# A change to a kernel

A Trainium2 kernel in raw Bass. Each change is traced through the code before it is run; then its result is given, and at the end why.

## The inputs

From the reference program:

~~~python
kernel_name = 'mk_macaron_d1_jaxref_r8_44e826'
~~~

The reference program's inputs, by name, type and shape:

~~~text
L0_attn_x: float32 [1, 2048, 128]
L0_attn_Wq: float32 [128, 128]
L0_attn_bq: float32 [128]
L0_attn_Wk: float32 [128, 128]
L0_attn_bk: float32 [128]
L0_attn_Wv: float32 [128, 128]
L0_attn_bv: float32 [128]
L0_attn_Wo: float32 [128, 128]
L0_attn_bo: float32 [128]
L0_ffn_ln1_w: float32 [128]
L0_ffn_ln2_w: float32 [128]
L0_ffn_wq: float32 [128, 128]
L0_ffn_wk: float32 [128, 64]
L0_ffn_wv: float32 [128, 64]
L0_ffn_wo: float32 [128, 128]
L0_ffn_router_w: float32 [128, 8]
L0_ffn_w_gate: float32 [8, 128, 448]
L0_ffn_w_up: float32 [8, 128, 448]
L0_ffn_w_down: float32 [8, 448, 128]
~~~

## The kernel

This version passes the check below. Parts that the changes do not touch are left out, as marked.

~~~python
import numpy as np
import concourse.bass as bass
from concourse import mybir
F32 = mybir.dt.float32
BF16 = mybir.dt.bfloat16
I32 = mybir.dt.int32
ALU = mybir.AluOpType
ACT = mybir.ActivationFunctionType
AX = mybir.AxisListType
T, D = 2048, 128
TT = T // 128
H, HD = 16, 8
HPG = 4
NG = H // HPG
# ... lines 15 to 22 stand in the diff
SCALE = float(1.0 / np.sqrt(np.float32(HD)))
MASKED = -1e30
ONES = float(np.array([0x3F803F80], np.uint32).view(np.float32)[0])
LN_EPS, RMS_EPS = 1e-5, 1e-6
W_Q, W_QR, W_K, W_KR, W_V = range(5)
V_LN1, V_BV, V_BO, V_LN2 = range(4)
# ... lines 29 to 35 stand in the diff
XR, OR = 8, 4
def core_schedule():
    chunks = []
    for g in range(NG):
        chunks += [(g, c) for c in range(NC)]
    todo = []
# ... lines 42 to 50 stand in the diff
    hop = 215.0
    pe = dve = act = 0.0
    banks = [0.0] * MB
    turn = done = 0
    split_due, late, ready = [], [], {}
    operands = [0.0, 0.0] + [float("inf")] * (NG - 2)
    def run_late(bank):
        nonlocal pe, dve
        kind, j, at = late.pop(0)
        pe = max(pe, at, banks[bank]) + (900 if kind == "project" else 450)
        dve = max(dve, pe + hop) + {"normalise": 500, "turn": 650, "project": 2600}[kind]
        banks[bank] = dve + hop - (2000 if kind == "project" else 0)
        events.append((kind, j))
        c = j if kind != "normalise" else chunks[j][1]
        if kind == "normalise" and chunks[j][0] == NG - 1:
            late.insert(0, ("turn", c, dve + hop))
        elif kind == "turn":
            late.insert(0, ("project", c, dve + hop))
    def fill(until, now, limit=0.0):
        nonlocal pe, dve, turn, done
        forced = until is not None
        bank = turn % MB
        limit = max(limit, pe)
        if split_due and (max(split_due[0][1], banks[bank]) <= limit or
# ... lines 75 to 96 stand in the diff
            if final:
                dve += 180
                split_due.append((j, dve + hop))
        turn += 1
        return True
    def main(start, length, now):
        nonlocal pe
        while fill(None, now, start) and pe < start:
            pass
# ... lines 106 to 111 stand in the diff
            g, c = chunks[j]
# ... lines 113 to 124 stand in the diff
                    operands[g + 1] = pe + 25000
        if s:
# ... lines 127 to 138 stand in the diff
        turn += 1
    return chunks, events, pe
def macaron_kernel(nc, x_in, w5, b4, vecs, wo_w, rope, router, w_gate, w_up, w_down, out):
    def sb(name, shape, dt=F32):
        return nc.alloc_sbuf_tensor(name, shape, dt)
# ... lines 144 to 151 stand in the diff
    onat = sb("onat", [128, TT, D])
    arena = sb("arena", [128, 11 * CH])
    hn = onat
    def tmp(n):
        return arena[:, n * CH:(n + 1) * CH]
    otf = sb("otf", [128, 2, CH])
    rec = sb("rec", [128, 2, CH])
    w5s = otf[:, :, :].rearrange("p a t -> p (a t)")[:, 0:5 * D].rearrange("p (w d) -> p w d", w=5)
# ... lines 160 to 166 left out
    pay = arena[:, 0:TOPK * TT * ROW].rearrange("p (k t c) -> p k t c", k=TOPK, c=ROW)
    xr0 = TOPK * TT * ROW
    xring = arena[:, xr0:xr0 + XR * ROW].rearrange("p (b c) -> p b c", b=XR)
# ... lines 170 to 177 left out
    before = sb("before", [128, E, E])
    inti = sb("inti", [128, NSLOT + TT], I32)
    rw = sb("rw", [128, NSLOT * E])
    cnt = sb("cnt", [128, 4, E])
    posf = sb("posf", [128, TOPK, TT])
    posi = sb("posi", [128, TOPK, TT], I32)
# ... lines 184 to 191 stand in the diff
    mv = sb("mv", [128, TT, 2])
    rst = sb("rst", [128, 4, TT])
# ... lines 194 to 200 stand in the diff
    ps = nc.alloc_psum_tensor("ps", [128, 8, CH], F32)
    pflat = probs[:, :, :, :].rearrange("p a h t -> p (a h t)")
    sgb = [pflat[:, i * CH:i * CH + M] for i in (0, 1)]
    acb = [pflat[:, i * CH:i * CH + M] for i in (2, 3)]
    atb = [pflat[0:MR, i * CH:(i + 1) * CH].rearrange("p (c t) -> p c t", c=MC) for i in (4, 5)]
    qsplit = nc.dram_tensor("qsplit", [3, 128, T], BF16, kind="Internal").ap()
    ksplit = nc.dram_tensor("ksplit", [5, 128, T], BF16, kind="Internal").ap()
    guard = nc.dram_tensor("guard", [MD, 3, 16, 128], BF16, kind="Internal").ap()
    sent = nc.dram_tensor("sent", [NSLOT * 128, ROW], F32, kind="Internal").ap()
    results = nc.dram_tensor("results", [TOPK * T, D], F32, kind="Internal").ap()
    weights_loaded = nc.alloc_semaphore("weights_loaded")
    sems = []
    def sem(name):
        s = nc.alloc_semaphore(name)
        sems.append(s)
        return s
    x_loaded = sem("x_loaded")
    const_ready = sem("const_ready")
    dve_s = sem("dve_s")
    pool_s = sem("pool_s")
# ... lines 221 to 230 left out
    part1_ready = sem("part1_ready")
    part2_ready = sem("part2_ready")
    values_projected = sem("values_projected")
# ... lines 234 to 240 stand in the diff
    scores_ready = sem("scores_ready")
    probs_ready = sem("probs_ready")
    masked = sem("masked")
    values_weighted = sem("values_weighted")
    filler_ready = sem("filler_ready")
    filler_used = sem("filler_used")
    maxima_ready = sem("maxima_ready")
    guard_split = sem("guard_split")
    guard_ready = [sem(f"guard_ready{k}") for k in range(MD)]
    guard_stored = [sem(f"guard_stored{k}") for k in range(MD)]
    output_copied = sem("output_copied")
# ... lines 252 to 278 left out
    results_loaded = [sem(f"results_loaded{c}") for c in range(NC)]
# ... lines 280 to 283 left out
    chunks, events, _ = core_schedule()
    def group_end(g):
        return HPG * sum(TPC * (c + 1) for gg, c in chunks if gg <= g)
    pbuf = [arena[:, 8 * CH:11 * CH][:, k * 3 * CH // 2:(k + 1) * 3 * CH // 2] for k in (0, 1)]
    pbuf.append(rec[:, :, :].rearrange("p a t -> p (a t)")[:, 0:3 * CH // 2])
    def parts(i):
        return pbuf[i % PB].bitcast(BF16).rearrange("p (l t) -> p l t", l=3)
    def stored(i):
        return sum(32 if k % 2 else 16 for k in range(i % PB, i + 1, PB))
# ... lines 293 to 308 stand in the diff
            sp.dma_start(xs[:, :, :], x_in.rearrange("(t p) d -> p t d", p=128)).then_inc(x_loaded, 16)
# ... lines 310 to 320 stand in the diff
            pool.iota(inti[:, NSLOT:], pattern=[[128, TT]], base=0, channel_multiplier=0).then_inc(pool_s, 1)
            pool.iota(rowid[:, :, :], pattern=[[T, TOPK], [128, TT]], base=0, channel_multiplier=1).then_inc(pool_s, 1)
            pool.memset(padrow[:, :], 0.0).then_inc(pool_s, 1)
            pool.memset(below[:, :], 0.0).then_inc(pool_s, 1)
            pool.memset(ones[:, :], 1.0).then_inc(pool_s, 1)
            pool.memset(before[:, :, :], 0.0).then_inc(pool_s, 1)
            pool.wait_ge(pool_s, n + 8)
            pool.iota(padrow[:, D + 1:D + 2].bitcast(I32), pattern=[[0, 1]], base=TOPK * T,
                      channel_multiplier=1).then_inc(const_ready, 1)
            pool.affine_select(out=below[:, :], in_=below[:, :], compare_op=ALU.is_ge, fill=1.0,
                               base=0, pattern=[[-1, 128]], channel_multiplier=1).then_inc(const_ready, 1)
            pool.affine_select(out=before[:, :, :], in_=before[:, :, :], compare_op=ALU.is_ge, fill=1.0,
# ... lines 333 to 349 stand in the diff
        with nc.Block() as block:
            @block.sync
            def _(sp):
# ... lines 353 to 357 left out
                sp.dma_start(wos[:, :], wo_w[one].rearrange("o p d -> (o p) d")).then_inc(params_loaded, 16)
                sp.dma_start(rtab, rope[one].rearrange("o p a t -> (o p) a t")).then_inc(params_loaded, 16)
                def load_first(c):
# ... lines 361 to 367 stand in the diff
                    sp.dma_start(qsplit[:, :, cols].rearrange("l p t -> p l t"), parts(2 * c)).then_inc(parts_stored[2 * c % PB], 16)
                    sp.wait_ge(part2_ready, 2 * c + 2)
                    sp.dma_start(ksplit[0:3, :, cols].rearrange("l p t -> p l t"),
                                 parts(2 * c + 1)).then_inc(parts_stored[(2 * c + 1) % PB], 16)
                    sp.dma_start(ksplit[3:5, :, cols].rearrange("l p t -> p l t"),
# ... lines 373 to 375 left out
                load_first(NC - 1)
                load_operands(sp, 1, slice(0, T), group_loaded[1])
# ... lines 378 to 380 left out
                for ev in events:
                    if ev[0] == "maxout":
                        j = ev[1]
# ... lines 384 to 394 stand in the diff
                                sp.dma_start(dst, src).then_inc(weights_loaded, 16)
                        elif j == BULK + len(bulk):
                            sp.dma_start(sent.rearrange("(j p) c -> p j c", p=128),
# ... lines 398 to 404 stand in the diff
            def _(dve):
                n = [0]
                def link(ins):
                    n[0] += 1
                    ins.then_inc(dve_s, 1)
                    dve.wait_ge(dve_s, n[0])
# ... lines 411 to 419 left out
                for t in range(TT):
                    ins = dve.tensor_scalar(x1[:, t, :], xs[:, t, :], mv[:, t, 0:1], rst[:, 0, t:t + 1],
                                            ALU.subtract, ALU.mult)
# ... lines 423 to 430 left out
                with dve.If(layer == 1):
                    dve.memset(rst[:, 3, :], 1.0).then_inc(dve_s, 1)
                with dve.If(layer != 1):
                    dve.tensor_copy(rst[:, 3, :], rst[:, 1, :]).then_inc(dve_s, 1)
                n[0] += 1
                dve.wait_ge(dve_s, n[0])
                dve.wait_ge(params_loaded, 80)
                def norms(c):
                    for t in range(TPC * c, TPC * (c + 1)):
                        ins = dve.tensor_scalar(x1[:, t, :], xs[:, t, :], mv[:, t, 0:1], rst[:, 0, t:t + 1],
                                                ALU.subtract, ALU.mult)
# ... lines 442 to 447 left out
                def remainder(i):
                    dve.wait_ge(part0_ready, i + 1)
                    dve.tensor_tensor(tmp(6 + i % 2), tmp(4 + i % 2), parts(i)[:, 0, :], ALU.subtract).then_inc(remainder_ready, 1)
                for c in range(NC):
                    cols = slice(c * CH, (c + 1) * CH)
                    for which in (0, 1):
# ... lines 454 to 456 left out
                        for k in (0, 1):
                            dve.wait_ge(projected, 2 * i + k + 1)
                            dve.scalar_tensor_tensor(tmp(2 * (i % 2) + k), ps[:, 2 + 2 * which + k, :],
                                                     b4s[:, 2 * which + k:2 * which + k + 1], rtab[:, k, cols],
# ... lines 461 to 465 left out
                    if c + 2 < NC:
                        norms(c + 2)
                    dve.wait_ge(values_projected, c + 1)
                    dve.tensor_tensor(vv[:, TPC * c:TPC * (c + 1), :, 0:HD],
                                      ps[:, 6 + c % 2, :].rearrange("p (t h d) -> p t h d", t=TPC, h=H),
                                      vbc[:, V_BV:V_BV + 1, :].rearrange("p o (h d) -> p o h d", h=H).broadcast_to(
                                          [128, TPC, H, HD]), ALU.add).then_inc(values_ready, 1)
                dve.wait_ge(part2_ready, 2 * NC - 2)
# ... lines 474 to 480 stand in the diff
                    n[0] += 1
                    ins.then_inc(dve_core_s, 1)
                    dve.wait_ge(dve_core_s, n[0])
# ... lines 484 to 498 stand in the diff
                            if j >= MD:
                                dve.wait_ge(guard_split, j - MD + 1)
                            dve.tensor_reduce(mx[:, j % MD, :], mpart[:, j % MD, :, :, 0:c + 1].rearrange("p h q c -> p (h q) c"), axis=AX.X,
                                              op=ALU.max, negate=True).then_inc(maxima_ready, 1)
# ... lines 503 to 516 stand in the diff
                        turned = ps[:, bank, :].rearrange("p (q h r) -> p q h r", q=TPC, r=32)
                        link(dve.reciprocal(rden[:, :, :, :], turned[:, :, :, HD:HD + 1]))
                        dve.tensor_tensor(
                            onat[:, TPC * c:TPC * (c + 1), 32 * g:32 * g + 32].rearrange("p q (h i) -> p q h i", i=HD),
                            turned[:, :, :, 0:HD], rden[:, :, :, :].broadcast_to([128, TPC, HPG, HD]),
                            ALU.mult).then_inc(filler_used, 1)
                        dve.wait_ge(filler_used, mi)
                        dve.engine_nop().then_inc(output_normalised, 1)
                    elif kind == "turn":
                        c = ev[1]
                        dve.tensor_copy(hT[:, c * CH:(c + 1) * CH], ps[:, bank, :]).then_inc(filler_used, 1)
                    elif kind == "project":
                        c = ev[1]
                        rows = slice(TPC * c, TPC * (c + 1))
                        y = rec[:, 0, :].rearrange("p (t d) -> p t d", d=D)
                        dve.tensor_tensor(y, ps[:, bank, :].rearrange("p (t d) -> p t d", d=D),
                                          vbc[:, V_BO:V_BO + 1, :].broadcast_to([128, TPC, D]),
                                          ALU.add).then_inc(filler_used, 1)
                        dve.wait_ge(filler_used, mi)
                        with dve.If(layer == 1):
                            dve.tensor_tensor(xs[:, rows, :], xs[:, rows, :], y, ALU.add).then_inc(residual_added, 1)
                        with dve.If(layer != 1):
                            dve.tensor_tensor(x1[:, rows, :], x1[:, rows, :], y, ALU.add).then_inc(residual_added, 1)
                        dve.wait_ge(residual_added, c + 1)
                        for k in range(TPC):
                            t = TPC * c + k
                            ins = dve.tensor_tensor_reduce(rec[:, 1, k * D:(k + 1) * D], x1[:, t, :], x1[:, t, :],
                                                           1.0, 0.0, ALU.mult, ALU.add, rst[:, 2, t:t + 1])
# ... lines 545 to 553 stand in the diff
                                       ALU.subtract).then_inc(part2_ready, 1)
                for i in range(2 * NC):
                    pool.wait_ge(terms_ready, 2 * i + 2)
# ... lines 557 to 561 left out
                        third(i - 1)
                third(2 * NC - 1)
# ... lines 564 to 581 stand in the diff
                act.activation(rst[:, 0, :], rst[:, 0, :], ACT.Sqrt).then_inc(roots_ready, 1)
                act.wait_ge(variance_ready, 2)
                act.activation(rst[:, 1, :], rst[:, 1, :], ACT.Sqrt).then_inc(roots_ready, 1)
                def second(i):
                    act.wait_ge(remainder_ready, i + 1)
                    act.activation(parts(i)[:, 1, :], tmp(6 + i % 2), ACT.Copy).then_inc(part1_ready, 1)
                def turned(c):
                    act.wait_ge(tokens_turned, c + 1)
                    act.activation(hT[:, c * CH:(c + 1) * CH], ps[:, c % 2, :], ACT.Copy).then_inc(tokens_copied, 1)
                turned(0)
                for c in range(NC):
                    if c + 1 < NC:
                        turned(c + 1)
                    for i in (2 * c, 2 * c + 1):
# ... lines 596 to 598 left out
                        act.activation(parts(i)[:, 0, :], tmp(4 + i % 2), ACT.Copy).then_inc(part0_ready, 1)
                        if i:
                            second(i - 1)
# ... lines 602 to 622 stand in the diff
                    for k in range(TPC):
                        t = TPC * c + k
# ... lines 625 to 627 left out
                        ins = pe.transpose(ps[:, c % 2, k * 128:(k + 1) * 128], hn[:, t, :], identf[:, :])
                    ins.then_inc(tokens_turned, 1)
                turn_tokens(0)
                for c in range(NC):
                    if c + 1 < NC:
# ... lines 633 to 635 left out
                    for w in range(4):
                        if c:
                            pe.wait_ge(terms_ready, 4 * (c - 1) + w + 1)
                        pe.matmul(ps[:, 2 + w, :], w5s[:, w, :], hT[:, c * CH:(c + 1) * CH],
# ... lines 640 to 642 left out
                    for k in range(TPC):
                        t = TPC * c + k
                        ins = pe.matmul(ps[:, 6 + c % 2, k * 128:(k + 1) * 128], hT[:, t * 128:(t + 1) * 128],
                                        w5s[:, W_V, :], start=True, stop=True)
                    ins.then_inc(values_projected, 1)
                pe.wait_ge(terms_ready, 4 * NC)
                pe.wait_ge(values_ready, NC)
                mi = 0
                pe.wait_ge(output_zeroed, 1)
# ... lines 652 to 677 stand in the diff
                        pe.wait_ge(maxima_ready, j + 1)
                        pe.transpose(ps[0:16, bank, 0:128], mx[:, j % MD, :], identf[:, :]).then_inc(filler_ready, 1)
                    elif kind == "normalise":
                        j = ev[1]
                        pe.wait_ge(output_copied, j + 1)
                        for k in range(TPC):
                            ins = pe.transpose(ps[:, bank, k * 128:(k + 1) * 128],
                                               otf[:, j % 2, k * 128:(k + 1) * 128], identf[:, :])
                        ins.then_inc(filler_ready, 1)
                        written = mi
                    elif kind == "turn":
                        c = ev[1]
                        pe.wait_ge(filler_used, written)
                        for k in range(TPC):
                            ins = pe.transpose(ps[:, bank, k * 128:(k + 1) * 128], onat[:, TPC * c + k, :], identf[:, :])
                        ins.then_inc(filler_ready, 1)
                        written = mi
                    elif kind == "project":
                        c = ev[1]
                        pe.wait_ge(filler_used, written)
                        for k in range(TPC):
                            t = TPC * c + k
                            ins = pe.matmul(ps[:, bank, k * 128:(k + 1) * 128], hT[:, t * 128:(t + 1) * 128],
# ... lines 701 to 720 stand in the diff
                        q0 = max(0, kt - TPC * c) * 128
# ... lines 722 to 731 stand in the diff
        with nc.Block() as block:
            @block.tensor
            def _(pe):
                with pe.If(layer != 1):
                    for c in range(NC):
                        if c >= 2:
                            pe.wait_ge(h2_copied, c - 1)
                        for k in range(TPC):
                            t = TPC * c + k
                            pe.wait_ge(h2_ready, t + 1)
                            ins = pe.transpose(ps[:, 4 + c % 2, k * 128:(k + 1) * 128], pay[:, 0, t, 0:D], identf[:, :])
                        ins.then_inc(h2_turned, 1)
                    pe.wait_ge(weights_loaded, 64)
                    for t in range(TT):
                        pe.wait_ge(h2_copied, t // TPC + 1)
                        ins = pe.matmul(ps[:, 6, t * E:(t + 1) * E], hT[:, t * 128:(t + 1) * 128], rts[:, :],
# ... lines 748 to 751 left out
                    pe.matmul(ps[:, 7, 0:TT * E], below[:, :], taken, start=True, stop=True)
                    pe.matmul(ps[:, 7, TT * E:2 * TT * E], ones[:, :], taken, start=True, stop=True).then_inc(ranks_ready, 1)
            @block.scalar
            def _(act):
                with act.If(layer != 1):
                    act.wait_ge(squares_ready, 1)
                    act.activation(rst[:, 2, :], rst[:, 2, :], ACT.Sqrt).then_inc(root_ready, 1)
                    for c in range(NC):
                        act.wait_ge(h2_turned, c + 1)
                        act.activation(hT[:, c * CH:(c + 1) * CH], ps[:, 4 + c % 2, :], ACT.Copy).then_inc(h2_copied, 1)
                    act.wait_ge(logits_shifted, 1)
                    act.activation(gw[:, 0, :, :], gw[:, 0, :, :], ACT.Exp).then_inc(logits_exp, 1)
            @block.vector
            def _(dve):
                with dve.If(layer != 1):
                    n = [0]
                    def link(ins):
                        n[0] += 1
                        ins.then_inc(dve_router_s, 1)
                        dve.wait_ge(dve_router_s, n[0])
# ... lines 772 to 778 left out
                    lg = ps[:, 6, 0:TT * E].rearrange("p (t e) -> p t e", e=E)
                    shape = [128, TT, E]
                    def wide(k):
                        return gs[:, k, :].rearrange("p (t o) -> p t o", o=1).broadcast_to(shape)
                    revb = rev[:, :].rearrange("p (o e) -> p o e", o=1).broadcast_to(shape)
                    link(dve.tensor_reduce(gs[:, 0, :], lg, axis=AX.X, op=ALU.max))
                    dve.tensor_tensor(gw[:, 0, :, :], lg, wide(0), ALU.subtract).then_inc(logits_shifted, 1)
# ... lines 786 to 789 left out
                    def pick(src, dst, peak, at):
                        link(dve.tensor_reduce(gs[:, peak, :], src, axis=AX.X, op=ALU.max))
                        link(dve.tensor_tensor(gw[:, 7, :, :], src, wide(peak), ALU.is_equal))
                        link(dve.tensor_tensor(gw[:, 7, :, :], gw[:, 7, :, :], revb, ALU.mult))
                        link(dve.tensor_reduce(gs[:, at, :], gw[:, 7, :, :], axis=AX.X, op=ALU.max))
                        link(dve.tensor_tensor(dst, revb, wide(at), ALU.is_equal))
# ... lines 796 to 805 left out
                    link(dve.tensor_copy(tot, ps[:, 7, TT * E:2 * TT * E].rearrange("p (t e) -> p t e", e=E)))
                    a, b = tot, 3
                    step = 1
                    while step < TT:
                        dst = gw[:, b, :, :]
                        dve.tensor_copy(dst[:, 0:step, :], a[:, 0:step, :])
                        link(dve.tensor_tensor(dst[:, step:TT, :], a[:, step:TT, :], a[:, 0:TT - step, :], ALU.add))
                        a, b = dst, 10 - b
                        step *= 2
# ... lines 815 to 840 left out
            def _(pool):
# ... lines 842 to 846 left out
        with nc.Block() as block:
            @block.gpsimd
            def _(pool):
# ... lines 850 to 866 left out
            def _(sp):
                with sp.If(layer != 1):
# ... lines 869 to 876 left out
                    for c in range(NC):
                        for k in range(TOPK):
                            rows = slice(k * T + c * CH, k * T + (c + 1) * CH)
# ... lines 880 to 883 left out
            def _(pe):
                def turn(u):
# ... lines 886 to 888 left out
                    pe.transpose(ps[:, 7, 0:128], xring[:, u % XR, 0:D], identf[:, :]).then_inc(tile_turned, 1)
# ... lines 890 to 925 left out
            def _(act):
                def copy_turned(u):
# ... lines 928 to 930 left out
                    act.activation(xt[:, u % 2, :], ps[:, 7, 0:128], ACT.Copy).then_inc(tile_copied, 1)
                with act.If(layer != 1):
                    copy_turned(0)
                    for i in range(NSLOT + 1):
                        if i + 1 < NSLOT:
                            copy_turned(i + 1)
                        if i < NSLOT:
# ... lines 938 to 940 left out
                            act.activation(sgb[i % 2], ps[:, 2 * (i % 2), 0:M], ACT.Silu).then_inc(silu_ready, 1)
                        if i:
# ... lines 943 to 946 left out
                            act.activation(atb[u % 2], ps[0:MR, 4 + u % 2, :].rearrange("p (c t) -> p c t", c=MC),
                                           ACT.Copy).then_inc(act_copied, 1)
            @block.vector
            def _(dve):
                with dve.If(layer != 1):
                    for i in range(NSLOT + 2):
                        if i < NSLOT:
# ... lines 954 to 958 left out
                            dve.scalar_tensor_tensor(acb[i % 2], sgb[i % 2], xring[:, i % XR, D:D + 1],
                                                     ps[:, 2 * (i % 2) + 1, 0:M], ALU.mult, ALU.mult).then_inc(act_ready, 1)
                        if i >= 2:
# ... lines 962 to 965 left out
                            dve.tensor_copy(obuf[:, u % OR, :], ps[:, 6, 0:D]).then_inc(out_copied, 1)
# ... lines 967 to 978 left out
    with nc.Block() as block:
        @block.sync
        def _(sp):
# ... lines 982 to 996 left out
def kernel(**inputs):
# ... lines 998 to 1004 left out
    def heads(w):
# ... lines 1006 to 1039 left out
~~~

## The check

Each version is built for the chip and then run in the instruction-level simulator with its race detector on. The run must end, and the outputs must be finite and agree with the reference within bounds. A version can fail by a data race, a semaphore race, a deadlock, NaN or inf, wrong values, a read of memory that it has not written, or a refusal by the build. The simulator fills memory that was never written with NaN and refuses most reads of bytes that still belong to an earlier tile.

## Change 1, to the kernel above

~~~diff
--- before.py
+++ after.py
@@ -15,8 +15,9 @@
 CH = 512
 NC = T // CH
 TPC = CH // 128
-KROWS = 96
-GUARD = 9 * HD
+NP = HPG // 2
+HALF = 64
+GUARD = HD
 E, M = 8, 448
 MC, MR = 4, 112
 NLAYER = 3
@@ -29,7 +30,8 @@
 TOPK = 2
 NSLOT = (TOPK * T + E * 127) // 128
 ROW = D + 2
-SB, MB = 3, 3
+SB, MB = 3, 2
+ACC = SB + 2 * MB
 BULK = 2 * NC
 PB = 3
 MD = 4
@@ -42,9 +44,9 @@
     for j, (g, c) in enumerate(chunks):
         units = []
         for qt in range(TPC):
-            units += [(j, qt, h, 1, kc) for h in range(HPG) for kc in range(c)]
-            some = min(HPG, TPC // (qt + 1))
-            units += [(j, qt, h, some, c) for h in range(0, HPG, some)]
+            units += [(j, qt, p, 1, kc) for p in range(NP) for kc in range(c)]
+            some = min(NP, TPC // (qt + 1))
+            units += [(j, qt, p, some, c) for p in range(0, NP, some)]
         todo += [("rowmax",) + u + (k == len(units) - 1,) for k, u in enumerate(units)]
     steps = [(j, kt) for j, (g, c) in enumerate(chunks) for kt in range(TPC * (c + 1))]
     events = []
@@ -75,22 +77,22 @@
                           forced and (done == len(todo) or todo[done][1] > until)):
             j, at = split_due.pop(0)
             pe = max(pe, banks[bank], at) + 220
-            dve = max(dve, pe + hop) + 1000
-            banks[bank] = dve - 400 + hop
-            ready[j] = dve + 5500
+            dve = max(dve, pe + hop) + 300
+            banks[bank] = dve + hop
+            ready[j] = dve + 7500
             events.append(("maxout", j))
         elif late and max(late[0][2], banks[bank]) <= limit:
             run_late(bank)
         else:
             if done == len(todo):
                 return False
-            _, j, qt, h, some, kc, final = todo[done]
+            _, j, qt, p, some, kc, final = todo[done]
             g, c = chunks[j]
             if not forced and (banks[bank] > limit or j > now + MD - 1 or operands[g] > limit):
                 return False
             width = min(CH, (TPC * c + qt + 1) * 128 - kc * CH) * some
-            pe = max(pe, banks[bank], operands[g]) + width / 2.4 + 3 + (56 * some if kc == c else 0)
-            dve = max(dve, pe + hop) + 65 + width * 1.04
+            pe = max(pe, banks[bank], operands[g]) + width / 2.4 + 6 + (112 * some if kc == c else 0)
+            dve = max(dve, pe + hop) + 65 + 2 * width * 1.04
             banks[bank] = dve + hop
             events.append(todo[done])
             done += 1
@@ -106,6 +108,7 @@
         pe = max(pe, start) + length
     exp_at = {}
     values_at = {}
+    acc_free = 0.0
     for s in range(len(steps) + 1):
         j, kt = steps[s] if s < len(steps) else (len(chunks), 0)
         if s < len(steps):
@@ -113,12 +116,13 @@
             while j not in ready:
                 fill(j, j)
             n = CH - max(0, kt - TPC * c) * 128
-            for h in range(HPG):
-                u = HPG * s + h
-                main(max(exp_at.get(u - SB, 0.0) + hop, ready[j]), n / 2.4 + 3, j)
-                act = max(act, pe + hop, values_at.get(s - 2, 0.0) + hop) + 52 + n * 0.83
-                exp_at[u] = act
-                events.append(("scores", s, j, kt, h))
+            for p in range(NP):
+                u = HPG * s + 2 * p
+                main(max(exp_at.get(u + 1 - SB, 0.0) + hop, ready[j]), 2 * n / 2.4 + 6, j)
+                for k in (0, 1):
+                    act = max(act, pe + hop, values_at.get(s - 2, 0.0) + hop) + 52 + n * 0.83
+                    exp_at[u + k] = act
+                events.append(("scores", s, j, kt, p))
             if s and g and (c, kt) == (1, 0):
                 events.append(("reload", g - 1))
                 if g + 1 < NG:
@@ -127,12 +131,13 @@
             pj, pk = steps[s - 1]
             n = CH - max(0, pk - TPC * chunks[pj][1]) * 128
             masking = 900 if pk >= TPC * chunks[pj][1] else 0
-            main(exp_at[HPG * s - 1] + hop + masking, 4 * n / 2.4 + 60, min(j, len(chunks) - 1))
+            main(max(exp_at[HPG * s - 1] + hop + masking, acc_free), 4 * n / 2.4 + 200, min(j, len(chunks) - 1))
             values_at[s - 1] = pe
             events.append(("values", s - 1, pj, pk))
             if pj != j:
                 events.append(("evacuate", pj))
                 act = max(act, pe + hop) + 480
+                acc_free = act + hop
                 late.append(("normalise", pj, act + hop))
     while late:
         run_late(turn % MB)
@@ -144,8 +149,10 @@
     xs = sb("xs", [128, TT, D])
     x1 = sb("x1", [128, TT, D])
     hT = sb("hT", [128, T])
-    qa = sb("qa", [128, 2, HPG, T], BF16)
-    ka = sb("ka", [128, 2, HPG, T], BF16)
+    qa = sb("qa", [128, 2, NP, T], BF16)
+    ka = sb("ka", [128, 2, NP, T], BF16)
+    qx = sb("qx", [128, 2, NP, T], BF16)
+    kx = sb("kx", [128, 2, NP, T], BF16)
     vv = sb("vv", [128, TT, H, HD + 1])
     probs = sb("probs", [128, 2, HPG, CH])
     rtab = probs[:, :, :, :].rearrange("p a h t -> p a (h t)")
@@ -184,8 +191,8 @@
     etf = sb("etf", [128, NSLOT])
     eti = sb("eti", [128, NSLOT], I32)
     identf = sb("identf", [128, 128])
-    identb = sb("identb", [128, 128], BF16)
-    mask_rows = sb("mask_rows", [128, 128], BF16)
+    identb = sb("identb", [128, 2, 128], BF16)
+    mask_rows = sb("mask_rows", [128, 2, 128], BF16)
     revi = sb("revi", [128, E], mybir.dt.int32)
     rev = sb("rev", [128, E])
     stats = sb("stats", [128, TT, 6])
@@ -194,7 +201,8 @@
     mpart = sb("mpart", [128, MD, HPG, TPC, NC])
     mx = sb("mx", [128, MD, 16])
     m3 = arena[0:16, CH:CH + MD * 3 * 64].bitcast(BF16).rearrange("p (j l t) -> p j l t", j=MD, l=3)
-    mr = arena[0:16, 0:128]
+    mraw = arena[0:16, 0:MD * 128].rearrange("p (j t) -> p j t", j=MD)
+    mr = arena[0:16, 2 * CH:2 * CH + 128]
     rden = sb("rden", [128, TPC, HPG, 1])
     gw = rec[:, :, :].rearrange("p a (b t e) -> p (a b) t e", t=TT, e=E)
     gs = sb("gs", [128, 6, TT])
@@ -234,7 +242,8 @@
     values_ready = sem("values_ready")
     parts_stored = [sem(f"parts_stored{k}") for k in range(PB)]
     params_loaded = sem("params_loaded")
-    guard_zeroed = sem("guard_zeroed")
+    maxima_copied = sem("maxima_copied")
+    maxima_parts = sem("maxima_parts")
     output_zeroed = sem("output_zeroed")
     chunk_loaded = [sem(f"chunk_loaded{c}") for c in range(NC)]
     group_loaded = [sem(f"group_loaded{g}") for g in range(NG)]
@@ -293,16 +302,20 @@
     def masks_to(j, kt):
         return TPC * j + kt - TPC * chunks[j][1] + 1
     def load_operands(sp, g, cols, done):
-        b, heads, rows = g % 2, slice(g * HPG, (g + 1) * HPG), 3 * HD
-        for r in range(3):
-            for src, at, dst in ((qsplit, 0, qa), (ksplit, r * HD, ka)):
-                sp.dma_start(dst[r * rows:(r + 1) * rows, b, :, cols],
-                             src.rearrange("l (i h) t -> (l i) h t", h=H)[at:at + rows, heads, cols]
-                             ).then_inc(done, 16)
-    def guard_rows(b):
-        return qa[64:96, b, :, :].rearrange("p h t -> p (h t)").bitcast(F32)
-    def key_guard(b):
-        return ka[64:96, b, :, :].rearrange("p h t -> p (h t)").bitcast(F32)
+        b, rows = g % 2, 3 * HD
+        qs = qsplit.rearrange("l (i g p o) t -> (l i) g o p t", g=NG, o=2, p=NP)[:, g]
+        ks = ksplit.rearrange("l (i g p o) t -> (l i) g o p t", g=NG, o=2, p=NP)[:, g]
+        for o in (0, 1):
+            at = HALF * o
+            for r, n in ((0, rows), (1, rows), (2, HALF - 2 * rows)):
+                first = (r + 1) % 3 * HD
+                sp.dma_start(qa[at + r * rows:at + r * rows + n, b, :, cols], qs[0:n, o, :, cols]).then_inc(done, 16)
+                sp.dma_start(ka[at + r * rows:at + r * rows + n, b, :, cols],
+                             ks[first:first + n, o, :, cols]).then_inc(done, 16)
+            sp.dma_start(qx[at:at + HD, b, :, cols], qs[2 * HD:3 * HD, o, :, cols]).then_inc(done, 16)
+            sp.dma_start(kx[at:at + HD, b, :, cols], ks[2 * HD:3 * HD, o, :, cols]).then_inc(done, 16)
+    def words(t):
+        return t[:, :, :, :].rearrange("p b h t -> p (b h t)").bitcast(F32)
     with nc.Block() as block:
         @block.sync
         def _(sp):
@@ -310,11 +323,11 @@
             sp.wait_ge(x_loaded, 16)
         @block.gpsimd
         def _(pool):
-            pool.memset(key_guard(1), ONES).then_inc(pool_s, 1)
+            pool.memset(words(qx), 0.0).then_inc(pool_s, 1)
             pool.wait_ge(pool_s, 1)
             n = 1
-            for tile, value in ((identf, 0.0), (identb, 0.0), (mask_rows, 0.0)):
-                pool.memset(tile[:, :], value).then_inc(pool_s, 1)
+            for tile, value in ((identf[:, :], 0.0), (identb[:, :, :], 0.0), (mask_rows[:, :, :], 0.0)):
+                pool.memset(tile, value).then_inc(pool_s, 1)
                 n += 1
             pool.iota(revi[:, :], pattern=[[-1, E]], base=E, channel_multiplier=0).then_inc(pool_s, 1)
             pool.iota(inti[:, 0:NSLOT], pattern=[[1, NSLOT]], base=0, channel_multiplier=0).then_inc(pool_s, 1)
@@ -333,17 +346,26 @@
                                base=0, pattern=[[-1, E], [1, E]], channel_multiplier=0).then_inc(const_ready, 1)
             pool.tensor_copy(jstep[:, :], inti[:, 0:NSLOT]).then_inc(const_ready, 1)
             pool.tensor_copy(kstep[:, :], inti[:, NSLOT:]).then_inc(const_ready, 1)
-            for tile in (identf, identb):
-                pool.affine_select(out=tile[:, :], in_=tile[:, :], compare_op=ALU.not_equal, fill=1.0,
-                                   base=0, pattern=[[-1, 128]], channel_multiplier=1).then_inc(const_ready, 1)
-            pool.affine_select(out=mask_rows[:, :], in_=mask_rows[:, :], compare_op=ALU.is_ge, fill=MASKED,
+            pool.affine_select(out=identf[:, :], in_=identf[:, :], compare_op=ALU.not_equal, fill=1.0,
                                base=0, pattern=[[-1, 128]], channel_multiplier=1).then_inc(const_ready, 1)
+            def select(t, op, fill, base, step, channel):
+                pool.affine_select(out=t, in_=t, compare_op=op, fill=fill, base=base, pattern=[[step, t.shape[-1]]],
+                                   channel_multiplier=channel).then_inc(const_ready, 1)
+            select(identb[:, 0, :], ALU.not_equal, 1.0, 0, -1, 1)
+            select(identb[:, 1, HALF:128], ALU.not_equal, 1.0, 0, -1, 1)
+            select(identb[:, 1, 0:HALF], ALU.not_equal, 1.0, -HALF, -1, 1)
+            select(mask_rows[:, 0, :], ALU.is_ge, MASKED, 0, -1, 1)
+            select(mask_rows[:, 1, HALF:128], ALU.is_ge, MASKED, 0, -1, 1)
+            select(mask_rows[:, 1, 0:HALF], ALU.is_ge, MASKED, -HALF, -1, 1)
+            pool.wait_ge(const_ready, 12)
+            select(mask_rows[:, 1, HALF:128], ALU.is_ge, MASKED, HALF - 1, 0, -1)
+            select(mask_rows[:, 1, 0:HALF], ALU.is_ge, 0.0, -HALF, 0, 1)
             pool.tensor_copy(rev[:, :], revi[:, :]).then_inc(const_ready, 1)
-            pool.wait_ge(const_ready, 9)
+            pool.wait_ge(const_ready, 15)
         @block.vector
         def _(dve):
             dve.memset(vv[:, :, :, :], 1.0).then_inc(dve_s, 1)
-            dve.memset(key_guard(0), ONES).then_inc(dve_s, 1)
+            dve.memset(words(kx), ONES).then_inc(dve_s, 1)
             dve.wait_ge(dve_s, 2)
     nc.all_engine_barrier(sems_to_clear=all_sems)
     with nc.Fori(0, NLAYER) as layer:
@@ -361,7 +383,6 @@
                     for i in (2 * c, 2 * c + 1):
                         sp.wait_ge(parts_stored[i % PB], stored(i))
                     load_operands(sp, 0, slice(c * CH, (c + 1) * CH), chunk_loaded[c])
-                sp.wait_ge(guard_zeroed, 2)
                 for c in range(NC):
                     cols = slice(c * CH, (c + 1) * CH)
                     sp.wait_ge(part2_ready, 2 * c + 1)
@@ -384,11 +405,14 @@
                         g, c = chunks[j]
                         sp.wait_ge(guard_split, j + 1)
                         if j >= MD:
-                            sp.wait_ge(guard_ready[j % MD], 16 * (j // MD))
+                            sp.wait_ge(guard_ready[j % MD], 32 * (j // MD))
                         sp.dma_start(guard[j % MD].rearrange("l r t -> r l t"), m3[:, j % MD, :, :]).then_inc(guard_stored[j % MD], 16)
                         sp.wait_ge(guard_stored[j % MD], 16 * (j // MD + 1))
-                        sp.dma_start(qa[GUARD:GUARD + 3, g % 2, :, c * CH:(c + 1) * CH],
-                                     guard[j % MD].rearrange("l (h q) t -> l h (q t)", h=HPG)).then_inc(guard_ready[j % MD], 16)
+                        for o in (0, 1):
+                            at = HALF * o + GUARD
+                            sp.dma_start(qx[at:at + 3, g % 2, :, c * CH:(c + 1) * CH],
+                                         guard[j % MD].rearrange("l (p o q) t -> l o p (q t)", p=NP, o=2)[:, o]
+                                         ).then_inc(guard_ready[j % MD], 16)
                         if BULK <= j < BULK + len(bulk):
                             dst, src = bulk[j - BULK]
                             with sp.If(layer == 0):
@@ -398,7 +422,7 @@
                                          padrow[:, :].rearrange("p (o c) -> p o c", o=1).broadcast_to([128, NSLOT, ROW])
                                          ).then_inc(sent_reset, 16)
                     elif ev[0] == "reload" and ev[1] + 2 < NG:
-                        sp.wait_ge(guard_zeroed, ev[1] + 3)
+                        sp.wait_ge(scores_ready, group_end(ev[1]))
                         load_operands(sp, ev[1] + 2, slice(0, T), group_loaded[ev[1] + 2])
                 sp.wait_ge(sent_reset, 16)
             @block.vector
@@ -474,7 +498,7 @@
                 remainder(2 * NC - 1)
                 dve.wait_ge(rotated, 2 * NC)
                 dve.wait_ge(values_ready, NC)
-                dve.memset(ps[:, 6:8, :], 0.0).then_inc(output_zeroed, 1)
+                dve.memset(ps[:, ACC, :], 0.0).then_inc(output_zeroed, 1)
                 mi = 0
                 n = [0]
                 def link(ins):
@@ -484,15 +508,15 @@
                 for ev in events:
                     kind = ev[0]
                     if kind in ("rowmax", "maxout", "normalise", "turn", "project"):
-                        bank = SB + mi % MB
+                        bank = SB + 2 * (mi % MB)
                         mi += 1
                         dve.wait_ge(filler_ready, mi)
                     if kind == "rowmax":
-                        _, j, qt, h0, some, kc, final = ev
+                        _, j, qt, p, some, kc, final = ev
                         g, c = chunks[j]
                         w = min(CH, (TPC * c + qt + 1) * 128 - kc * CH)
-                        dve.tensor_reduce(mpart[:, j % MD, h0:h0 + some, qt, kc],
-                                          ps[:, bank, 0:some * w].rearrange("p (h w) -> p h w", h=some),
+                        dve.tensor_reduce(mpart[:, j % MD, 2 * p:2 * (p + some), qt, kc].rearrange("p (k o) -> p o k", o=2),
+                                          ps[:, bank:bank + 2, 0:some * w].rearrange("p o (k w) -> p o k w", k=some),
                                           axis=AX.X, op=ALU.max).then_inc(filler_used, 1)
                         if final:
                             dve.wait_ge(filler_used, mi)
@@ -503,14 +527,10 @@
                     elif kind == "maxout":
                         j = ev[1]
                         if j >= MD:
-                            dve.wait_ge(guard_ready[j % MD], 16 * (j // MD))
-                        src = ps[0:16, bank, 0:128]
-                        link(dve.tensor_copy(m3[:, j % MD, 0, :], src))
-                        dve.tensor_tensor(mr, src, m3[:, j % MD, 0, :], ALU.subtract).then_inc(filler_used, 1)
+                            dve.wait_ge(guard_split, j - MD + 1)
+                        dve.tensor_copy(mraw[:, j % MD, :], ps[0:16, bank, 0:128]).then_inc(filler_used, 1)
                         dve.wait_ge(filler_used, mi)
-                        link(dve.tensor_copy(m3[:, j % MD, 1, :], mr))
-                        dve.tensor_tensor(m3[:, j % MD, 2, :], mr, m3[:, j % MD, 1, :],
-                                          ALU.subtract).then_inc(guard_split, 1)
+                        dve.engine_nop().then_inc(maxima_copied, 1)
                     elif kind == "normalise":
                         j = ev[1]
                         g, c = chunks[j]
@@ -545,9 +565,6 @@
                         link(ins)
             @block.gpsimd
             def _(pool):
-                for b in (0, 1):
-                    pool.memset(guard_rows(b), 0.0).then_inc(guard_zeroed, 1)
-                pool.wait_ge(guard_zeroed, 2)
                 def third(i):
                     pool.wait_ge(part1_ready, i + 1)
                     pool.tensor_tensor(parts(i)[:, 2, :], tmp(6 + i % 2), parts(i)[:, 1, :],
@@ -564,18 +581,28 @@
                 pool.wait_ge(part2_ready, 2 * NC)
                 for ev in events:
                     if ev[0] == "scores":
-                        _, s, j, kt, h = ev
-                        if kt >= TPC * chunks[j][1] and h == HPG - 1:
+                        _, s, j, kt, p = ev
+                        if kt >= TPC * chunks[j][1] and p == NP - 1:
                             pool.wait_ge(probs_ready, HPG * (s + 1))
                             own = probs[:, s % 2, :, 0:128]
                             pool.affine_select(out=own, in_=own, compare_op=ALU.is_ge, fill=0.0, base=0,
                                                pattern=[[0, HPG], [1, 128]], channel_multiplier=-1
                                                ).then_inc(masked, 1)
-                    elif ev[0] == "reload" and ev[1] + 2 < NG:
-                        pool.wait_ge(scores_ready, group_end(ev[1]))
-                        pool.wait_ge(masked, TPC * NC * (ev[1] + 1) + TPC)
-                        pool.memset(guard_rows(ev[1] % 2), 0.0).then_inc(guard_zeroed, 1)
-                        pool.wait_ge(guard_zeroed, ev[1] + 3)
+                    elif ev[0] == "maxout":
+                        j = ev[1]
+                        pool.wait_ge(maxima_copied, j + 1)
+                        if j >= MD:
+                            pool.wait_ge(guard_stored[j % MD], 16 * (j // MD))
+                        raw = mraw[:, j % MD, :]
+                        pool.tensor_copy(m3[:, j % MD, 0, :], raw).then_inc(maxima_parts, 1)
+                        pool.wait_ge(maxima_parts, 3 * j + 1)
+                        pool.tensor_tensor(mr, raw, m3[:, j % MD, 0, :], ALU.subtract).then_inc(maxima_parts, 1)
+                        pool.wait_ge(maxima_parts, 3 * j + 2)
+                        pool.tensor_copy(m3[:, j % MD, 1, :], mr).then_inc(maxima_parts, 1)
+                        pool.wait_ge(maxima_parts, 3 * j + 3)
+                        pool.tensor_tensor(m3[:, j % MD, 2, :], mr, m3[:, j % MD, 1, :],
+                                           ALU.subtract).then_inc(guard_split, 1)
+                        pool.wait_ge(guard_split, j + 1)
             @block.scalar
             def _(act):
                 act.wait_ge(variance_ready, 1)
@@ -602,21 +629,22 @@
                 second(2 * NC - 1)
                 for ev in events:
                     if ev[0] == "scores":
-                        _, s, j, kt, h = ev
+                        _, s, j, kt, p = ev
                         g, c = chunks[j]
                         n = CH - max(0, kt - TPC * c) * 128
-                        u = HPG * s + h
-                        if s >= 2 and h == 0:
+                        if s >= 2 and p == 0:
                             act.wait_ge(values_weighted, s - 1)
-                        act.wait_ge(scores_ready, u + 1)
-                        act.activation(probs[:, s % 2, h, 0:n], ps[:, u % SB, 0:n], ACT.Exp,
-                                       scale=SCALE).then_inc(probs_ready, 1)
+                        for h in (2 * p, 2 * p + 1):
+                            u = HPG * s + h
+                            act.wait_ge(scores_ready, u + 1)
+                            act.activation(probs[:, s % 2, h, 0:n], ps[:, u % SB, 0:n], ACT.Exp,
+                                           scale=SCALE).then_inc(probs_ready, 1)
                     elif ev[0] == "evacuate":
                         j = ev[1]
                         act.wait_ge(values_weighted, sum(TPC * (c + 1) for _, c in chunks[:j + 1]))
                         if j >= 2:
                             act.wait_ge(output_normalised, j - 1)
-                        act.activation(otf[:, j % 2, :], ps[:, 6 + j % 2, :], ACT.Copy).then_inc(output_copied, 1)
+                        act.activation(otf[:, j % 2, :], ps[:, ACC, :], ACT.Copy).then_inc(output_copied, 1)
             @block.tensor
             def _(pe):
                 def turn_tokens(c):
@@ -652,26 +680,34 @@
                 for ev in events:
                     kind = ev[0]
                     if kind in ("rowmax", "maxout", "normalise", "turn", "project"):
-                        bank = SB + mi % MB
+                        bank = SB + 2 * (mi % MB)
                         if mi >= MB:
                             pe.wait_ge(filler_used, mi - MB + 1)
                         mi += 1
                     if kind == "rowmax":
-                        _, j, qt, h0, some, kc, final = ev
+                        _, j, qt, p0, some, kc, final = ev
                         g, c = chunks[j]
                         b = g % 2
-                        if qt == 0 and h0 == 0 and (kc == 0 or c == 0):
-                            pe.wait_ge(group_loaded[g] if g else chunk_loaded[c], 16 * 6)
+                        if qt == 0 and p0 == 0 and (kc == 0 or c == 0):
+                            pe.wait_ge(group_loaded[g] if g else chunk_loaded[c], 16 * 16)
                         tile = TPC * c + qt
                         n = min(CH, (tile + 1) * 128 - kc * CH)
                         diag = kc == c
                         for k in range(some):
-                            dst = ps[:, bank, k * n:(k + 1) * n]
-                            ins = pe.matmul(dst, qa[0:KROWS, b, h0 + k, tile * 128:(tile + 1) * 128],
-                                            ka[0:KROWS, b, h0 + k, kc * CH:kc * CH + n], start=True, stop=not diag)
-                            if diag:
-                                ins = pe.matmul(dst[:, n - 128:n], identb[:, :], mask_rows[:, :],
-                                                start=False, stop=True)
+                            for o in (0, 1):
+                                rows = slice(HALF * o, HALF * (o + 1))
+                                ins = pe.matmul(ps[:, bank + o, k * n:(k + 1) * n],
+                                                qa[rows, b, p0 + k, tile * 128:(tile + 1) * 128],
+                                                ka[rows, b, p0 + k, kc * CH:kc * CH + n],
+                                                start=k == 0, stop=not diag)
+                        if diag:
+                            for k in range(some):
+                                for half in (0, 1):
+                                    for o in (0, 1):
+                                        rows = slice(HALF * o, HALF * (o + 1))
+                                        ins = pe.matmul(ps[:, bank + o, (k + 1) * n - 128:(k + 1) * n],
+                                                        identb[rows, half, :], mask_rows[rows, half, :],
+                                                        start=False, stop=half == 1 and k == some - 1)
                         ins.then_inc(filler_ready, 1)
                     elif kind == "maxout":
                         j = ev[1]
@@ -701,20 +737,26 @@
                                             wos[:, :], start=True, stop=True)
                         ins.then_inc(filler_ready, 1)
                     elif kind == "scores":
-                        _, s, j, kt, h = ev
+                        _, s, j, kt, p = ev
                         g, c = chunks[j]
                         b = g % 2
-                        if kt == 0 and h == 0:
-                            pe.wait_ge(guard_ready[j % MD], 16 * (j // MD + 1))
+                        if kt == 0 and p == 0:
+                            pe.wait_ge(guard_ready[j % MD], 32 * (j // MD + 1))
                         q0 = max(0, kt - TPC * c) * 128
                         n = CH - q0
-                        u = HPG * s + h
-                        if u >= SB:
-                            pe.wait_ge(probs_ready, u - SB + 1)
-                        dst = ps[:, u % SB, 0:n]
-                        pe.matmul(dst, ka[0:KROWS, b, h, kt * 128:(kt + 1) * 128],
-                                  qa[0:KROWS, b, h, c * CH + q0:(c + 1) * CH],
-                                  start=True, stop=True).then_inc(scores_ready, 1)
+                        u = HPG * s + 2 * p
+                        if u + 1 >= SB:
+                            pe.wait_ge(probs_ready, u + 1 - SB + 1)
+                        keys = slice(kt * 128, (kt + 1) * 128)
+                        queries = slice(c * CH + q0, (c + 1) * CH)
+                        for o in (0, 1):
+                            rows = slice(HALF * o, HALF * (o + 1))
+                            pe.matmul(ps[:, (u + o) % SB, 0:n], ka[rows, b, p, keys], qa[rows, b, p, queries],
+                                      start=True, stop=False)
+                        for o in (0, 1):
+                            rows = slice(HALF * o, HALF * (o + 1))
+                            pe.matmul(ps[:, (u + o) % SB, 0:n], kx[rows, b, p, keys], qx[rows, b, p, queries],
+                                      start=False, stop=True).then_inc(scores_ready, 1)
                     elif kind == "values":
                         _, s, j, kt = ev
                         g, c = chunks[j]
@@ -722,10 +764,10 @@
                         pe.wait_ge(probs_ready, HPG * (s + 1))
                         if kt >= TPC * c:
                             pe.wait_ge(masked, masks_to(j, kt))
-                        if kt == 0 and j >= 2:
-                            pe.wait_ge(output_copied, j - 1)
+                        if kt == 0 and j >= 1:
+                            pe.wait_ge(output_copied, j)
                         for h in range(HPG):
-                            ins = pe.matmul(ps[32 * h:32 * h + HD + 1, 6 + j % 2, q0:CH],
+                            ins = pe.matmul(ps[32 * h:32 * h + HD + 1, ACC, q0:CH],
                                             vv[:, kt, g * HPG + h, :], probs[:, s % 2, h, 0:CH - q0],
                                             start=kt == 0, stop=kt == TPC * (c + 1) - 1)
                         ins.then_inc(values_weighted, 1)
~~~

### Trace

1. The diff, hunk by hunk.
 - Constants: `NP`, `HALF=64`, `GUARD=8`, `MB=2`, `ACC=SB+2*MB=7`.
 - Scheduler: head pairs, new costs, `ready[j] = dve + 7500`.
 - SBUF: `qa`/`ka` halved, `qx`/`kx` added, `identb`/`mask_rows` doubled; `mraw` added, `mr` moved.
 - Semaphores: `guard_zeroed` replaced by `maxima_copied` and `maxima_parts`.
 - `load_operands`: 16 DMAs. Setup: memsets of `qx`/`kx`, mask selects.
 - SP: guard stored into `qx` by two DMAs; reload waits on `scores_ready`.
 - DVE: paired row maxima, and maxout is only a copy. Pool: the three-way split moves here.
 - ACT/PE: paired scores on 64-row tiles, one accumulator bank 7.

2. PSUM banks. Fillers use `SB + 2 * (mi % MB)`: banks 3,4 and 5,6; scores use 0..2; `ACC` is 7. Do row tiles share a bank? `bank + o` and `(u + o) % SB` put the two tiles in different banks. For scores u=2, banks 2 and 0 are written after `pe.wait_ge(probs_ready, u + 1 - SB + 1)`, which is 1, so exp 0 has drained bank 0. Closed. Filler reuse at mi=2 waits `filler_used` 1, which frees banks 3,4.

3. Accumulation. With some=2, k=0 has `start=True` and k=1 `start=False` in the same bank at disjoint columns. The Trainium skill says that `first_mm` clears the bank's bits and a later write without it overwrites where the bit is clear. The masks come after both and add. Closed. For `ACC`, chunk j≥1 waits `output_copied >= j` before its first matmul, so ACT has read chunk j-1.

4. Mask tables. For p<64, `identb[p,1,64+p]=1`; for p=64+i, `identb[64+i,1,i]=1`. `mask_rows[:,1]` for p<64 must be row 64+p: its low half is zeroed by the select with base -64, and its high half is masked where i>p. For p≥64 the high half is filled by base 63, channel -1, and the low half is masked where i>p-64. The count is 5+1+3+3=12, then 2 and `rev` give 15. Both waits agree.

5. Operands. The three row blocks are 24+24+16=64 rows. Query parts (0,1,2),(0,1,2),(0,1) meet key parts (1,2,0),(2,0,1),(0,1); `qx`/`kx` add (2,2). Whether `ksplit` layers 3 and 4 repeat parts 0 and 1 rests partly on left-out lines, but the windows start at 8, 16 and 0 as those five layers require. DMAs: 2×(6+2)=16, against the wait `16 * 16`. The rest of `qx` is zero and of `kx` ones, so unused rows contribute nothing and rows 8..10 carry the guard. Reloads do not touch rows 8..63 of `kx`. `qa`+`ka` lose 32 KiB and `qx`+`kx` add 32 KiB; over these four tensors space is level.

6. Reload: `scores_ready` at `group_end(ev[1])` is raised on the last matmul of each head, after the group's row-max matmuls on the same in-order PE. No operand is overwritten early.

7. Guard counts. Two DMAs add 32 per generation; PE waits `32 * (j // MD + 1)`. `maxima_parts` rises 3 per chunk; waits 3j+1, 3j+2, 3j+3 match. `mraw` slot reuse waits `guard_split >= j - MD + 1`, after the pool's last read of it.

8. Arena addresses of the split, in fp32 columns on partitions 0..15.
 - `mraw`: 0..512.
 - `m3 = arena[0:16, CH:CH + MD * 3 * 64]`: 512..512+768=1280. One slot is 3×64=192 columns: slot 0 512..704, slot 1 704..896, slot 2 896..1088, slot 3 1088..1280.
 - `mr = arena[0:16, 2 * CH:2 * CH + 128]`: 1024..1152.
 Does `mr` lie inside `m3`? Slot 2, l=2 is 896+128=1024..1088; slot 3, l=0 is 1088..1152. The overlap is exact: `mr` covers the last part of slot 2 and the first part of slot 3. The old `mr` at 0..128 did not.

9. Serial effect. At j=2, `m3[:,2,2,:]` is written over the first half of `mr`, element by element behind the read, and then holds the right part. At j=3 the pool writes `m3[:,3,0,:]`, then `pool.tensor_tensor(mr, raw, m3[:, j % MD, 0, :], ALU.subtract)` overwrites those 64 columns with fp32 remainders. The store then ships halves of fp32 words as the leading guard part. The low halves have arbitrary exponents, so chunk 3's scores can be driven to overflow or to empty rows.

10. Cross-engine effect. SP reads slot j%MD by `sp.dma_start(guard[j % MD]..., m3[:, j % MD, :, :])` after `guard_split >= j+1`. The pool's next chunk writes `mr`. Its waits are `maxima_copied >= j+2` and, for the next chunk's own slot, `guard_stored[(j+1) % MD]`. For j+1=4 that is `guard_stored[0] >= 16`, which says nothing about the store of slot 3. So the write of `mr` at j=4 hits columns 1088..1152 while the store of chunk 3 may still be reading them.

11. Is there an indirect order? The one candidate is PE waiting `guard_ready[3]` at the first scores of chunk 3, before the transpose of maxout 4. That needs those scores to come earlier in `events`. The scheduler sets `ready[3]` 7500 after maxout 3, and `main` keeps filling until that start. Row maxima of chunk 4 are 6 units: about 600 + 1130 + 2×865 + 2×1130 = 5.7 us of DVE time, plus 0.18 and hop 0.2. That fits in 7.5 us; j=4 is within `now + MD - 1` and `operands[1]` is 0. So maxout 4 is emitted ahead of chunk 3's scores, whether chunk 3 was forced or done early. A late normalise could shift it, but 1.4 us of slack remains. PE then has no `guard_ready[3]` wait before it, DVE waits only for `guard_split >= 1`, and no chain reaches chunk 3's store.

12. The earlier pair, `mr` at j=3 against the store of chunk 2 (columns 1024..1088): chunk 3 has 30 units, too many for the 7.5 us gap, so chunk 2's scores probably come first and order it. This pair need not race. Pairs (7,8) and (11,12) repeat the case of (3,4).

13. Weighing. The overlap of `mr` with `m3` is certain. It yields a write unordered against the DMA read of slot 3 at j=4, and wrong guard bytes for chunk 3, whose scores come after maxout 4 in the event order. The race is therefore met first; overflow or wrong values would follow from step 9 if the race were not reported. The remaining hunks close. The forecast is a failure by a data race on the arena.

Verdict before the run: it fails with a data race (chance of passing: 3 in 100).

### Result

The version produced NaN or inf.

~~~text
NonfiniteError: dt.float32@ps_set:[[4096, 128], [1, 512]]_acted has 6784 nonfinite elements, 10.3515625%
~~~

## Trying a fix

Step 9 found this fault. The 6784 nonfinite elements equal 53 × 128 in a `[128, 512]` ACT result: likely 53 queries of chunk 3, infinite after Exp over all 128 keys. `mr` needs storage outside `m3`; the consumed `mraw` slot supplies it without claiming other arena columns.

~~~diff
--- before.py
+++ after.py
@@ -203,5 +203,4 @@
     m3 = arena[0:16, CH:CH + MD * 3 * 64].bitcast(BF16).rearrange("p (j l t) -> p j l t", j=MD, l=3)
     mraw = arena[0:16, 0:MD * 128].rearrange("p (j t) -> p j t", j=MD)
-    mr = arena[0:16, 2 * CH:2 * CH + 128]
     rden = sb("rden", [128, TPC, HPG, 1])
     gw = rec[:, :, :].rearrange("p a (b t e) -> p (a b) t e", t=TT, e=E)
@@ -594,5 +593,5 @@
                         if j >= MD:
                             pool.wait_ge(guard_stored[j % MD], 16 * (j // MD))
-                        raw = mraw[:, j % MD, :]
+                        raw = mr = mraw[:, j % MD, :]
                         pool.tensor_copy(m3[:, j % MD, 0, :], raw).then_inc(maxima_parts, 1)
                         pool.wait_ge(maxima_parts, 3 * j + 1)
~~~

Each remainder now replaces its own raw maximum at the same address, after the leading part is complete, so neither slot 2 nor slot 3 of `m3` is overwritten. DVE already waits for `guard_split` before reusing the slot, which is raised after the last read of the remainder. No count or space total changes. The unordered write of step 10 goes as well. The main risk is a second fault in paired masks or later groups that the early overflow hid. Chance of passing: 88 in 100.

The patched version passed the check.

The pass bears out the overlap of `mr` with `m3` as the fault, and the patch cures it: remainders now go into the slot of `mraw` whose raw maxima are used up. It gives up only the separate scratch. `guard_split` still protects that slot's reuse. The run does not show which chunk or how many queries overflowed, nor prove any hunk alone, and the patched version was not run on a chip.

## Why change 1 failed

The deciding rule comes from the code: two live buffers may not share bytes, however well each step waits for the one before. Before the change `mr` lay at columns 0..128 of `arena`, below `m3`. The change gave those columns to `mraw` and put `mr` at `2 * CH`, short of the end of `m3` at 1280. A chip would be harmed too: the overwrite follows Pool's own waited order.

The trace in hindsight. Steps 8 and 9 found the real fault, and step 9 even named overflow. Step 13 went wrong in `The race is therefore met first`.

It rested on step 11's hand-run of `core_schedule`, which added six DVE costs and trusted 1.4 us of slack to cover anything else before `ready[3]`. Even if maxout 4 precedes chunk 3's scores in `events`, that orders PE's queue. Pool's write of `mr` at j=4 still waits for the transpose, `maxima_copied` and one Pool copy, while PE can go on to chunk 3's scores once `guard_ready[3]` is up. Which of the two comes first was not shown.

The corruption at j=3 needed no schedule: the `maxima_parts` waits put it before `guard_split`, hence before the store and the scores. Step 13 itself called the overlap certain, so this fault should have decided over a race that hung on the schedule.

Step 9's element order at j=2 was also assumed. No run shows whether the j=4 write really races. The patched version lacks that pair, since `mr` no longer touches `m3`.

To carry over. When a scratch view carved from a shared arena is moved, list its columns against every neighbour in words of one size. If one engine's own waited sequence destroys live data, follow those bytes to the first value they make nonfinite before ranking a race that depends on a hand-run schedule above it.
